# A change to a kernel

A Trainium2 kernel in raw Bass. Each change is traced through the code before it is run; then its result is given, and at the end why.

## The inputs

From the reference program:

~~~python
kernel_name = 'mk_gnn_resnorm_d2_gnn_r8_73b5a0'
~~~

The reference program's inputs, by name, type and shape:

~~~text
x: float32 [12500, 128]
src: int32 [200000]
dst: int32 [200000]
L0_gnn_W_heads: float32 [8, 128, 64]
L0_gnn_a_heads: float32 [8, 128]
L0_gnn_gamma_h: float32 [8, 64]
L0_gnn_beta_h: float32 [8, 64]
L0_gnn_W_out: float32 [512, 128]
L0_gnn_a_out: float32 [256]
L0_gnn_gamma_o: float32 [128]
L0_gnn_beta_o: float32 [128]
L0_gnn_W_res: float32 [128, 128]
L0_gnn_b_res: float32 [128]
L1_gnn_Wl0: float32 [128, 128]
L1_gnn_Wr0: float32 [128, 128]
L1_gnn_b0: float32 [128]
L1_gnn_g0: float32 [128]
L1_gnn_be0: float32 [128]
L1_gnn_rm0: float32 [128]
L1_gnn_rv0: float32 [128]
L1_gnn_Wl1: float32 [128, 128]
L1_gnn_Wr1: float32 [128, 128]
L1_gnn_b1: float32 [128]
L1_gnn_g1: float32 [128]
L1_gnn_be1: float32 [128]
L1_gnn_rm1: float32 [128]
L1_gnn_rv1: float32 [128]
~~~

## The kernel

This version passes the check below. Parts that the changes do not touch are left out, as marked.

~~~python
from contextlib import ExitStack
import numpy as np
import concourse.bass as bass
from concourse import mybir
F32 = mybir.dt.float32
I32 = mybir.dt.int32
I16 = mybir.dt.int16
BF16 = mybir.dt.bfloat16
ALU = mybir.AluOpType
ACT = mybir.ActivationFunctionType
AX = mybir.AxisListType.X
ds = bass.ds
N = 12500
E = 200000
D = 128
H = 8
DH = 64
NP_ = 125
NT = N // NP_
TC = 4
CH = TC * NP_
NC = N // CH
EP = 125
ET = E // EP
TH = 8
PAIRS = TH // 2
SB = ET // (2 * TH)
NPAIR = ET // 2
WIN = 22
NS = 5
SN = N // NS
NV = NS + 1
WHOLE = NS
SW = SN + WIN
NW = N + WIN
HP = H // 2
NFC = SN // CH
# ... lines 38 to 41 left out
SLOPE = 0.2
BN_EPS = 1e-5
LN_EPS = 1e-5
DEN_EPS = 1e-10
TINY = 1.2e-38
BIG = 1e30
class Links:
    def __init__(self, eng, sem, base=0):
        self.eng, self.sem, self.base, self.k = eng, sem, base, 0
    def __call__(self, ins):
        self.k += 1
        ins.then_inc(self.sem, 1)
        self.eng.wait_ge(self.sem, self.base + self.k)
def by_chunk(eng, *stages):
    with eng.Fori(0, NC // 2) as i:
        for stage in stages:
            for u in range(2):
                stage(i * 2, u)
    for stage in stages[:len(stages) * (NC % 2)]:
        stage(NC - 1, 0)
def gnn_kernel(nc, x, src_t, dst_t, dst, W_heads, a_heads, gamma_h, beta_h, W_out, a_out, gamma_o, beta_o,
               W_res, b_res, Wl0, Wr0, b0, g0, be0, rm0, rv0, Wl1, Wr1, b1, g1, be1, rm1, rv1, out):
    ctx = ExitStack()
    with ctx:
        def sb(name, shape, dt=F32):
            return ctx.enter_context(nc.sbuf_tensor(name, shape, dt))
        def psb(name, shape):
            return ctx.enter_context(nc.psum_tensor(name, shape, F32))
        def part(buf, p, at, *dims):
            n = int(np.prod(dims))
            names = "abc"[:len(dims)]
            v = buf[0:p, at:at + n]
            if len(dims) == 1:
                return v
            return v.rearrange(f"p ({' '.join(names)}) -> p {' '.join(names)}", **dict(zip(names, dims)))
        def sem(name):
            return ctx.enter_context(nc.semaphore(name))
        def dram(name, shape, dt=F32):
            return nc.dram_tensor(name, shape, dt).ap()
# ... lines 81 to 91 left out
        acc = sb("acc", [128, H * SW])
        den = sb("den", [3 * H, NW])
# ... lines 94 to 115 left out
        smax = sb("smax", [EP, TH, H])
# ... lines 117 to 120 left out
        ident = sb("ident", [128, 128])
# ... lines 122 to 124 left out
        zeros = sb("zeros", [128, 128])
# ... lines 126 to 151 left out
        col1 = sb("col1", [128, 2 * H])
        amax = sb("amax", [128, H])
        a8 = sb("a8", [H, 1])
        t8 = sb("t8", [H, H])
        nsc = part(acc, NP_, 0, NT, 2 * H)
# ... lines 157 to 169 left out
        NCAND = 2 * NS + NV
# ... lines 171 to 192 left out
        p_den = psc[:, 2, :]
# ... lines 194 to 196 left out
        alone = sem("alone")
# ... lines 198 to 206 left out
        mx_part = sem("mx_part")
        mx_t = sem("mx_t")
# ... lines 209 to 230 left out
        dve_w = sem("dve_w")
        dve_r = sem("dve_r")
        fl_ps = sem("fl_ps")
        fl_sb = sem("fl_sb")
        fl_out = [sem(f"fl_out{i}") for i in range(2)]
        fl_free = sem("fl_free")
        rng_done = sem("rng_done")
        def phase_sems(name, plain, primed=()):
            S = {k: sem(f"{name}_{k}") for k in tuple(plain) + tuple(primed)}
            S["primed"] = [S[k] for k in primed]
            return S
        n_x = phase_sems("n_x", ("in0", "in1", "xps", "row", "out0", "out1"), ("xsb", "mps", "msb", "stored"))
        n_bn = phase_sems("n_bn", ("in0", "in1", "bc"), ("row", "stat"))
        n_msg = phase_sems("n_msg", ("in0", "in1", "bc", "out0", "out1"), ("nrm", "mps", "row", "msb", "stored"))
        n_gn = phase_sems("n_gn", ("bc",), ("row",))
        n_den = [phase_sems(f"n_d{k}", ("cp", "dif", "ex", "parts", "rs"), ("ps", "dn", "tps", "rt")) for k in range(3)]
        n_fin = [phase_sems(f"n_f{k}", ("in0", "in1", "xps", "acp", "var", "std", "row", "own_a", "own_b", "out0", "out1"),
                            ("xsb", "mps", "msb", "stored")) for k in range(3)]
        block = ctx.enter_context(nc.Block())
        ENGINES = 5
        def phase_end(eng, k):
            eng.drain().then_inc(phase, 1)
            eng.wait_ge(phase, ENGINES * k)
        def node_ranges(eng, spec, run, after=None):
            def rounds(s0, v, lo, hi):
                longest = eng.value_load(lohi[0:1, ds(v + 2 * NS, 1)], min_val=1, max_val=N)
                with eng.Fori(0, longest, WIN) as w0:
                    run(s0, v, lo, hi, w0)
            if spec["parts"]:
                with eng.Fori(0, NS) as s:
                    lo = eng.value_load(lohi[0:1, ds(s + NS, 1)], min_val=0, max_val=SB - 1)
                    hi = eng.value_load(lohi[0:1, ds(s, 1)], min_val=1, max_val=SB)
                    rounds(s * SN, s, lo, hi)
                    if after:
                        after(s)
            else:
                rounds(0, WHOLE, 0, SB)
        def halves(eng, lo, hi, nxt, front, main):
            front(lo, 0, True)
            with eng.Fori(lo, hi) as b:
                main(b, 0, lambda: front(b, 1, False))
                eng.reg_mov(nxt, b + 1)
                eng.reg_alu(nxt, nxt, SB - 1, ALU.min)
                ahead = eng.snap(nxt, min_val=0, max_val=SB - 1)
                main(b, 1, lambda: front(ahead, 0, False))
        MAX_ROUNDS = NS * (SN // WIN + 1) + 3 * (N // WIN + 1)
        MAX_BLOCKS = (SB + 1) * MAX_ROUNDS
        MAX_HALVES = 2 * MAX_BLOCKS
        def count(eng, reg, most):
            eng.reg_add(reg, reg, 1)
            return eng.snap(reg, min_val=1, max_val=most)
        def value(eng, reg, most=MAX_HALVES):
            return eng.snap(reg, min_val=1, max_val=most)
# ... lines 284 to 287 left out
        def acc_view(spec):
            return acc8 if spec["heads"] == H else acc[:, 0:NW].rearrange("p (h n) -> p h n", h=1)
        def sums(q, h):
            return psa[:, q, 0:h * WIN]
        NCHUNK = HP * NFC
        def rows_of(table, c):
            return table[ds(c * CH, CH), :].rearrange("(t p) w -> p t w", p=NP_)
        def pool_pass(eng, spec, ni, nk):
# ... lines 296 to 310 left out
            node_ranges(eng, spec, run)
        def pool_store(eng, S, primed, src, table, width):
            def store(e, u):
                eng.wait_ge(S["row"], e + (u + 1 + primed))
                eng.dma_start(rows_of(table, e + u), src[:, u, :, 0:width]).then_inc(S[f"out{u}"], 16)
            def stored(e, u):
                eng.wait_ge(S[f"out{u}"], e * 8 + 16)
                eng.sem_inc(S["stored"], 1)
            by_chunk(eng, store, stored)
        @block.gpsimd
        def _(eng):
# ... lines 322 to 325 left out
            eng.memset(ones[:, :], 1.0).then_inc(cst, 1)
            eng.memset(zeros[:, :], 0.0).then_inc(cst, 1)
            link(eng.memset(ident[:, :], 0.0))
            link(eng.memset(sel[:, :, :], 0.0))
# ... lines 330 to 339 left out
            eng.iota(iota_w[:, :], pattern=[[1, WIN]], base=0, channel_multiplier=0,
                     allow_small_or_imprecise_dtypes=True).then_inc(cst, 1)
            eng.iota(pidx[:, 0:1], pattern=[[0, 1]], base=1, channel_multiplier=1,
                     allow_small_or_imprecise_dtypes=True).then_inc(cst, 1)
            eng.iota(pidx[:, 1:2], pattern=[[0, 1]], base=SB, channel_multiplier=-1,
                     allow_small_or_imprecise_dtypes=True).then_inc(cst, 1)
            eng.sem_inc(adx_ready, 2)
            eng.sem_inc(sums_ps, 2 * PAIRS)
# ... lines 348 to 378 left out
        def sp_pass(eng, spec, regs, bases):
            nb, ni, nf, nxt = regs
            k = spec.get("k")
            def load_idx(half, block_):
                eng.dma_start(idx[:, half * TH:half * TH + TH],
                              src_t[:, ds(block_ * (2 * TH) + half * TH, TH)]).then_inc(idx_in[half], 16)
            def run(s0, v, lo, hi, w0):
                def front(blk, half, first):
                    if not spec["weighted"]:
                        return
                    f = count(eng, nf, MAX_HALVES)
                    eng.load(bases, baser[0:1, ds(v * NPAIR + blk * (2 * PAIRS) + half * PAIRS, PAIRS)])
                    eng.wait_ge(adx_ready, f + 1 if first else f)
                    for q in range(PAIRS):
                        eng.reg_add(bases[q], bases[q], w0)
                        eng.reg_alu(bases[q], bases[q], spec["cols"], ALU.min)
                        at = eng.snap(bases[q], min_val=0, max_val=spec["cols"])
                        eng.dma_start(adw[:, half, q, 0:k], spec["window"][:, ds(at + s0, WIN), :]).then_inc(adw_in[half], 16)
                def main(blk, half, next_front):
                    if half == 0:
                        count(eng, nb, MAX_BLOCKS)
                        eng.reg_add(ni, ni, 1)
                    next_front()
                    eng.reg_mov(nxt[1], blk + 1)
                    eng.reg_alu(nxt[1], nxt[1], SB - 1, ALU.min)
                    eng.wait_ge(rows_in[half], value(eng, nb) * (16 * TH))
                    load_idx(half, eng.snap(nxt[1], min_val=0, max_val=SB - 1))
# ... lines 406 to 412 left out
            def after(s):
                for i in range(NCHUNK):
                    p, ck, u = i % HP, i // HP, i % 2
                    eng.wait_ge(fl_sb, s * NCHUNK + (i + 1 + 2))
                    eng.dma_start(y1_d[p, :, ds(s * SN + ck * CH, CH)], stg[:, u, :]).then_inc(fl_out[u], 16)
                    for k in ([i - 1] if i else []) + ([i] if i == NCHUNK - 1 else []):
                        eng.wait_ge(fl_out[k % 2], s * (16 * NCHUNK // 2) + 16 * (k // 2 + 1))
                        eng.sem_inc(fl_free, 1)
            node_ranges(eng, spec, run, after)
        def sp_node(eng, S, first, second=None):
            def load(e, u):
                eng.wait_ge(S["stored"], e + (u + 1))
                eng.dma_start(xt[:, u, :, :], rows_of(first, e + u)).then_inc(S[f"in{u}"], 16)
                if second is not None:
                    eng.dma_start(ht[:, u, :, :], rows_of(second, e + u)).then_inc(S[f"in{u}"], 16)
            by_chunk(eng, load)
        def chunk(src, at):
            return src[:, :, ds(at, CH)].rearrange("c p n -> p c n")
        @block.sync
        def _(eng):
# ... lines 433 to 438 left out
            def load(dst_, src_, **kw):
                eng.dma_start(dst_, src_, **kw).then_inc(sp_in, 16)
                n_in[0] += 1
            def store(dst_, src_):
                eng.dma_start(dst_, src_).then_inc(sp_out, 16)
                n_out[0] += 1
            def store_windows(table, k):
                for r in range(3):
                    store(table[r, 0:N, :].rearrange("(t p) c -> p t c", p=NP_), nw3[:, :, r * k:(r + 1) * k])
                    store(table[r, N:NW, :], nw3[0:WIN, 0, r * k:(r + 1) * k])
# ... lines 449 to 476 left out
            def load_chunk(e, u):
                eng.wait_ge(n_bn["stat"], e + (u + 1))
                eng.dma_start(y1[:, u, :, :], chunk(y1_d, (e + u) * CH)).then_inc(n_bn[f"in{u}"], 16)
# ... lines 480 to 482 left out
            def load_again(e, u):
                eng.wait_ge(n_msg["mps"], e + (u + 1))
                eng.dma_start(y1[:, u, :, :], chunk(y1_d, (e + u) * CH)).then_inc(n_msg[f"in{u}"], 16)
# ... lines 486 to 501 left out
            def sage_weights(Wl, Wr, vectors):
                load(w_a[:, :], Wl)
                load(w_b[:, :], Wr)
                for i, vec in enumerate(vectors):
                    load(vrow[:, i, :], vec.rearrange("(o n) -> o n", o=1).to_broadcast([128, D]))
                eng.wait_ge(sp_in, 16 * n_in[0])
# ... lines 508 to 518 left out
        LOADS_T = 16 * 13
# ... lines 520 to 523 left out
        def act_pass(eng, spec, nf, nm, nxt):
            h = spec["heads"]
            def front(blk, half, first):
                f = count(eng, nf, MAX_HALVES)
                eng.wait_ge(oht_ps, f)
                eng.activation(oht[:, :, :], p_oht[0:3 * WIN, :, 0:EP], ACT.Copy).then_inc(oht_sb, 1)
            def main(blk, half, next_front):
                m = count(eng, nm, MAX_HALVES)
                eng.wait_ge(exp_arg, m)
                eng.activation(wgt[:, half, :, 0:h], s_d[:, :, 0:h], ACT.Exp).then_inc(wgt_ready, 1)
                next_front()
            def after(s):
                for i in range(NCHUNK):
                    u = i % 2
                    eng.wait_ge(fl_ps, s * NCHUNK + (i + 1))
                    eng.wait_ge(fl_free, s * NCHUNK + (i + 1))
                    eng.activation(stg[:, u, :], psa[:, u, 0:CH], ACT.Copy).then_inc(fl_sb, 1)
            node_ranges(eng, spec, lambda s0, v, lo, hi, w0: halves(eng, lo, hi, nxt, front, main), after)
        def act_den(eng, S, h):
            def copy(e, u):
                eng.wait_ge(S["ps"], e + (u + 1))
                eng.activation(dslot[0:h, u, :], den[0:h, ds((e + u) * CH, CH)], ACT.Copy).then_inc(S["cp"], 1)
            by_chunk(eng, copy)
        def act_reciprocals(eng, S, h):
            eng.wait_ge(S["dif"], 1)
            eng.activation(rest[:, 0:NT * h], rest[:, 0:NT * h], ACT.Exp, scale=-1.0).then_inc(S["ex"], 1)
            eng.wait_ge(S["parts"], 1)
            def chunk_parts(e, u):
                eng.wait_ge(S["tps"], e + (u + 1))
                eng.activation(rslot[:, u, :, 0:3 * h], rparts[:, ds((e + u) * TC, TC), 0:3 * h],
                               ACT.Copy).then_inc(S["rs"], 1)
            def turned(e, u):
                eng.wait_ge(S["tps"], e + (u + 3))
                eng.activation(recT[0:3 * h, ds((e + u) * CH, CH)].rearrange("p (t n) -> p t n", t=TC),
                               p_turn[u][0:3 * h, 0:TC, 0:NP_], ACT.Copy).then_inc(S["rt"], 1)
            by_chunk(eng, chunk_parts, turned)
        def act_node(eng, S, affine, norm):
            def copies(e, u):
                eng.wait_ge(S["mps"], e + (u + 1))
                cols = acc[:, ds((e + u) * CH, CH)]
                if affine:
                    ins = eng.activation(aT[:, u, :], cols, ACT.Identity, bias=shf[:, 0:1], scale=scl[:, 0:1])
                else:
                    ins = eng.activation(aT[:, u, :], cols, ACT.Copy)
                ins.then_inc(S["acp"], 1)
                eng.wait_ge(S["xps"], e + (u + 1))
                eng.activation(xT[:, u, :], psc[:, u, 0:CH], ACT.Copy).then_inc(S["xsb"], 1)
            def deviation(e, u):
                eng.wait_ge(S["var"], e + (u + 1))
                eng.activation(lnr[:, u, :], lnr[:, u, :], ACT.Sqrt).then_inc(S["std"], 1)
            by_chunk(eng, copies, *([deviation] if norm else []))
        def act_sqrt(eng, ap, k):
            eng.wait_ge(sqrt_arg, k)
            eng.activation(ap, ap, ACT.Sqrt).then_inc(sqrt_done, 1)
        @block.scalar
        def _(eng):
# ... lines 580 to 583 left out
            eng.activation(identb[:, :], ident[:, :], ACT.Copy)
            eng.activation(selb[:, :, :], sel[:, :, :], ACT.Copy)
            eng.activation(onesb[:, :], ones[0:3, 0:128], ACT.Copy)
            phase_end(eng, 1)
            S = n_x
            def copy_x(e, u):
                eng.wait_ge(S["mps"], e + (u + 1))
                eng.wait_ge(S["xps"], e + (u + 1))
                eng.activation(xT[:, u, :], psc[:, u, 0:CH], ACT.Copy).then_inc(S["xsb"], 1)
            by_chunk(eng, copy_x)
            phase_end(eng, 2)
            act_pass(eng, G0, nf, nm, nxt)
            phase_end(eng, 3)
            act_den(eng, n_den[0], H)
            act_reciprocals(eng, n_den[0], H)
            act_sqrt(eng, scl[:, :], 1)
            phase_end(eng, 4)
            S = n_msg
            def copy_rows(e, u):
                eng.wait_ge(S["mps"], e + (u + 3))
                eng.wait_ge(S["stored"], e + (u + 1))
                products = psa[0:NP_, 2 * u:2 * u + 2, 0:2 * (D + 2)].rearrange("p a (b k) -> p a b k", b=2)
                eng.activation(nsc[:, ds((e + u) * TC, TC), 0:2].rearrange("p (a b) k -> p a b k", a=2),
                               products[:, :, :, D:D + 2], ACT.Copy).then_inc(S["msb"], 1)
                eng.activation(rowb[:, u, :, 0:D + 1].rearrange("p (a b) k -> p a b k", a=2),
                               products[:, :, :, 0:D + 1], ACT.Copy).then_inc(S["row"], 1)
            by_chunk(eng, copy_rows)
            phase_end(eng, 5)
            act_pass(eng, G1, nf, nm, nxt)
            phase_end(eng, 6)
            act_den(eng, n_den[1], 1)
            act_reciprocals(eng, n_den[1], 1)
            act_sqrt(eng, scl[:, 0:1], 2)
            phase_end(eng, 7)
            act_node(eng, n_fin[0], True, True)
            phase_end(eng, 8)
            phase_end(eng, 9)
            act_den(eng, n_den[2], 1)
            act_sqrt(eng, vrow[:, 4, :], 3)
            phase_end(eng, 10)
            act_node(eng, n_fin[1], False, False)
            phase_end(eng, 11)
            phase_end(eng, 12)
            act_sqrt(eng, vrow[:, 4, :], 4)
            phase_end(eng, 13)
            act_node(eng, n_fin[2], False, True)
            phase_end(eng, 14)
        nwins = []
        def pe_pass(eng, spec, regs):
            nb, nf, nm, nk, nxt = regs
            h, k = spec["heads"], spec.get("k")
            def front(blk, half, first):
                count(eng, nf, MAX_HALVES)
                if not spec["weighted"]:
                    return
                eng.wait_ge(ohb_ready, value(eng, nf))
                for j in range(TH):
                    last = eng.transpose(p_oht[0:3 * WIN, j, 0:EP], ohb[:, half, j, :], identb[0:EP, 0:EP])
                last.then_inc(oht_ps, 1)
                if first:
                    scores(half)
            def scores(half):
                f = value(eng, nf)
                eng.wait_ge(oht_sb, f)
                count(eng, nwins[half], MAX_HALVES)
                eng.wait_ge(adw_in[half], value(eng, nwins[half]) * (16 * PAIRS))
                for j in range(TH):
                    last = eng.matmul(p_adx[0:EP, j * k:(j + 1) * k], oht[:, j, :], adw[:, half, j // 2, 0:k],
                                      start=True, stop=True)
                last.then_inc(adx_ready, 1)
# ... lines 654 to 682 left out
            def after(s):
                eng.wait_ge(rng_done, s + 1)
                for i in range(NCHUNK):
                    p, ck, u = i % HP, i // HP, i % 2
                    eng.wait_ge(fl_sb, s * NCHUNK + (i + 1))
                    for r in range(2):
                        last = eng.matmul(psa[:, u, 0:CH], wz[:, 2 * p + r, :],
                                          acc8[:, 2 * p + r, ck * CH:(ck + 1) * CH], start=(r == 0), stop=(r == 1))
                    last.then_inc(fl_ps, 1)
                eng.wait_ge(fl_sb, (s + 1) * NCHUNK + 2)
            def run(s0, v, lo, hi, w0):
                kk = count(eng, nk, MAX_HALVES)
                eng.wait_ge(sums_used, kk * PAIRS + PAIRS)
                if spec["count"]:
                    eng.matmul(p_dens[1][0:h, 0:PAIRS * WIN], zeros[:, 0:h], ones[:, 0:PAIRS * WIN],
                               start=True, stop=True)
                for q in range(PAIRS):
                    eng.matmul(sums(q, h), zeros[:, :], ones[:, 0:h * WIN], start=True, stop=True).then_inc(sums_ps, 1)
                halves(eng, lo, hi, nxt, front, main)
            node_ranges(eng, spec, run, after)
        def pe_max(eng, h, k):
            eng.wait_ge(mx_part, k)
            eng.transpose(p_den[0:h, 0:EP], col1[0:EP, 0:h], ident[0:EP, 0:EP]).then_inc(mx_t, 1)
            eng.wait_ge(mx_diag, k)
            eng.matmul(p_adx[:, 0:h], ones[0:h, 0:128], t8[0:h, 0:h], start=True, stop=True).then_inc(mx_bc, 1)
        def pe_den(eng, S, h):
            def turn(e, u):
                eng.wait_ge(S["dn"], e + (u + 1))
                eng.wait_ge(S["cp"], e + (u + 1))
                eng.sem_inc(alone, 1)
                for t in range(TC):
                    last = eng.transpose(psa[0:NP_, u, t * h:(t + 1) * h], dslot[0:h, u, t * NP_:(t + 1) * NP_],
                                         ident[0:h, 0:h])
                last.then_inc(S["ps"], 1)
            by_chunk(eng, turn)
        def pe_reciprocals(eng, S, h):
            def turn(e, u):
                eng.wait_ge(S["rt"], e + (u + 1))
                eng.wait_ge(S["rs"], e + (u + 1))
                for t in range(TC):
                    last = eng.transpose(p_turn[u][0:3 * h, t, 0:NP_], rslot[:, u, t, 0:3 * h], identb[0:NP_, 0:NP_])
                last.then_inc(S["tps"], 1)
            by_chunk(eng, turn)
            eng.wait_ge(S["rt"], NC + 2)
            eng.sem_inc(alone, 1)
        def pe_transpose(eng, S, tile, loads):
            def stage(e, u):
                eng.wait_ge(S[f"in{u}"], e * (8 * loads) + 16 * loads)
                eng.wait_ge(S["xsb"], e + (u + 1))
                for t in range(TC):
                    last = eng.transpose(psc[:, u, t * NP_:(t + 1) * NP_], tile[:, u, t, :], ident[0:NP_, 0:NP_])
                last.then_inc(S["xps"], 1)
            return stage
        def pe_node(eng, S, tile, loads, left_w, right_w, bias, split):
            def products(e, u):
                eng.wait_ge(S["msb"], e + (u + 1))
                eng.wait_ge(S["acp"], e + (u + 1))
                eng.wait_ge(S["xsb"], e + (u + 3))
                for t in range(TC):
                    o = psa[0:NP_, u, t * D:(t + 1) * D]
                    cols = slice(t * NP_, (t + 1) * NP_)
                    left_o = psa[0:NP_, 2 + u, t * D:(t + 1) * D] if split else o
                    eng.matmul(left_o, aT[:, u, cols], left_w, start=True, stop=split)
                    eng.matmul(o, xT[:, u, cols], right_w, start=split, stop=False)
                    last = eng.matmul(o, ones[0:1, 0:NP_], bias, start=False, stop=True)
                last.then_inc(S["mps"], 1)
            by_chunk(eng, pe_transpose(eng, S, tile, loads), products)
        @block.tensor
        def _(eng):
# ... lines 752 to 756 left out
            eng.wait_ge(cand_ready, 1)
            eng.transpose(p_den[0:NCAND, 0:SB], cand[:, :], ident[0:SB, 0:SB]).then_inc(cand_t, 1)
            eng.wait_ge(lh_col, 1)
            eng.matmul(p_adx[0:1, 0:NCAND], ccol[:, 0:1], ident[0:NCAND, 0:NCAND], start=True, stop=True).then_inc(lh_row, 1)
            phase_end(eng, 1)
            S = n_x
            def node_scores(e, u):
                eng.wait_ge(S["msb"], e + (u + 1))
                eng.wait_ge(S["xsb"], e + (u + 3))
                for t in range(TC):
                    last = eng.matmul(psa[0:NP_, u, t * 2 * H:(t + 1) * 2 * H], xT[:, u, t * NP_:(t + 1) * NP_],
                                      wa[:, :], start=True, stop=True)
                last.then_inc(S["mps"], 1)
            by_chunk(eng, pe_transpose(eng, S, xt, 1), node_scores)
            eng.wait_ge(S["xsb"], NC + 2)
            pe_max(eng, H, 1)
            phase_end(eng, 2)
            pe_pass(eng, G0, regs)
            phase_end(eng, 3)
            pe_max(eng, H, 2)
            pe_den(eng, n_den[0], H)
            pe_reciprocals(eng, n_den[0], H)
            def spread_chunk(banks, e, u):
                for p in range(HP):
                    last = eng.matmul(banks[:, p, 0:CH], selb[:, p, :], recT[:, ds((e + u) * CH, CH)],
                                      start=True, stop=True)
                return last
            def spread_heads(e, u):
                eng.wait_ge(n_bn["row"], e + (u + 1))
                spread_chunk((psa, psc)[u], e, u).then_inc(n_bn["bc"], 1)
# ... lines 787 to 792 left out
            S = n_msg
            def spread_again(e, u):
                eng.wait_ge(S["nrm"], e + (u + 2))
                spread_chunk(psc, e, u).then_inc(S["bc"], 1)
            def messages(e, u):
                eng.wait_ge(S["nrm"], e + (u + 3))
                eng.wait_ge(S["row"], e + (u + 1))
                for t in range(TC):
                    o = psa[0:NP_, 2 * u + t // 2, (t % 2) * (D + 2):(t % 2 + 1) * (D + 2)]
                    for p in range(HP):
                        eng.matmul(o, y1[:, u, p, t * NP_:(t + 1) * NP_], wob[:, p, :], start=(p == 0), stop=False)
                    last = eng.matmul(o, ones[0:1, 0:NP_], brow[:, :], start=False, stop=True)
                last.then_inc(S["mps"], 1)
            by_chunk(eng, spread_again, messages)
            pe_max(eng, 1, 3)
            phase_end(eng, 5)
            pe_pass(eng, G1, regs)
            phase_end(eng, 6)
            pe_max(eng, 1, 4)
            pe_den(eng, n_den[1], 1)
            pe_reciprocals(eng, n_den[1], 1)
            def spread_row(e, u):
                eng.wait_ge(n_gn["row"], e + (u + 1))
                eng.matmul(psa[:, u, 0:CH], onesb[:, :], recT[0:3, ds((e + u) * CH, CH)],
                           start=True, stop=True).then_inc(n_gn["bc"], 1)
            by_chunk(eng, spread_row)
            phase_end(eng, 7)
            pe_node(eng, n_fin[0], xt, 1, ident[:, :], w_a[:, :], bres[:, :], False)
            phase_end(eng, 8)
            pe_pass(eng, S0, regs)
# ... lines 823 to 833 left out
            def __init__(self, eng, sem_, reg):
                self.eng, self.sem, self.reg, self.k = eng, sem_, reg, 0
                self.base = eng.snap(reg, min_val=0, max_val=16 * MAX_HALVES)
            def __call__(self, ins):
                self.k += 1
                ins.then_inc(self.sem, 1)
                self.eng.wait_ge(self.sem, self.base + self.k)
            def end(self):
                self.eng.reg_add(self.reg, self.reg, self.k)
        def dve_pass(eng, spec, regs, bases):
# ... lines 844 to 846 left out
            def pairs(ap):
                return ap.rearrange("p (q i) -> p q i", i=2)
            def run(s0, v, lo, hi, w0):
                def base_at(blk, half):
                    return ds(v * NPAIR + blk * (2 * PAIRS) + half * PAIRS, PAIRS)
# ... lines 852 to 895 left out
                    def weighted_onehots(q):
                        if q == 0:
                            eng.wait_ge(wgt_ready, m)
                        two = slice(2 * q, 2 * q + 2)
                        eng.tensor_tensor(rhs[:, half, two, 0:h * WIN].rearrange("p t (h j) -> p t h j", h=h),
                                          oh[:, half, two, :].unsqueeze(2).to_broadcast([EP, 2, h, WIN]),
                                          wgt[:, half, two, 0:h].unsqueeze(3).to_broadcast([EP, 2, h, WIN]),
                                          ALU.mult).then_inc(rhs_ready, 1)
                    add_sums(1 - half, weighted_onehots)
                    set_bases(blk, half)
                def set_bases(blk, half):
                    eng.load(bases, baser[0:1, base_at(blk, half)])
                    for q in range(PAIRS):
                        eng.reg_add(bases[q], bases[q], w0)
                        eng.reg_alu(bases[q], bases[q], spec["cols"], ALU.min)
                def add_sums(half, before=None):
                    kk = count(eng, nk, MAX_HALVES)
                    link = DynLinks(eng, dve_w, nl)
# ... lines 914 to 934 left out
            def after(s):
                link = Links(eng, dve_r, s * (NCHUNK + 3))
                link(eng.tensor_scalar(s1col[:, :], s1col[:, :], float(SN), None, ALU.add))
                link(eng.memset(roff[:, :], 0.0))
                eng.sem_inc(rng_done, 1)
                for i in range(NCHUNK):
                    p, ck = i % HP, i // HP
                    eng.wait_ge(fl_ps, s * NCHUNK + (i + 1))
                    end = SW if ck == NFC - 1 else (ck + 1) * CH
                    link(eng.memset(acc8[:, 2 * p:2 * p + 2, ck * CH:end], 0.0))
                link(eng.tensor_scalar(den[0:H, ds(s * SN + SN, WIN)], ones[0:H, 0:WIN], 0.0, None, ALU.mult))
                eng.sem_inc(alone, 1)
            node_ranges(eng, spec, run, after)
        @block.vector
        def _(eng):
            regs = [eng.alloc_register(f"{n}_dve") for n in ("nb", "nf", "nm", "nk", "nxt", "nl")]
            bases = [eng.alloc_register(f"base_dve{q}") for q in range(PAIRS)]
            for r in regs:
                eng.reg_mov(r, 0)
            link = Links(eng, dve_l)
            ts, tt = eng.tensor_scalar, eng.tensor_tensor
            def dve_max(h, src, k):
                eng.tensor_reduce(col1[0:EP, 0:h], src.rearrange("p m h -> p h m"), axis=AX, op=ALU.max).then_inc(mx_part, 1)
                eng.wait_ge(mx_t, k)
                link(eng.tensor_reduce(a8[0:h, :], p_den[0:h, 0:EP], axis=AX, op=ALU.max))
                ts(t8[0:h, 0:h], ident[0:h, 0:h], a8[0:h, 0:1], None, ALU.mult).then_inc(mx_diag, 1)
                eng.wait_ge(mx_bc, k)
                link(eng.tensor_copy(amax[:, 0:h], p_adx[:, 0:h]))
            def window_rows(h):
                sc, k = nsc[:, :, h:2 * h], 2 * h + 1
                link(tt(nlr[:, :, 0:h], sc, amax[0:NP_, 0:h].unsqueeze(1).to_broadcast([NP_, NT, h]), ALU.add))
                link(eng.scalar_tensor_tensor(nwin[:, :, h:2 * h], nlr[:, :, 0:h], SLOPE, nlr[:, :, 0:h], ALU.mult, ALU.max))
                link(eng.tensor_copy(nwin[:, :, 0:h], sc))
                link(eng.tensor_copy(bnode[:, 0:NT * h].rearrange("p (t h) -> p t h", h=h), nwin[:, :, h:2 * h]))
                link(eng.memset(nwin[:, :, 2 * h:2 * h + 1], 1.0))
                rest = nwin[:, :, 0:k]
                for r in range(3):
                    link(eng.tensor_copy(nw3[:, :, r * k:(r + 1) * k], rest))
                    if r < 2:
                        link(tt(nres[:, :, 0:k], rest, nw3[:, :, r * k:(r + 1) * k], ALU.subtract))
                        rest = nres[:, :, 0:k]
                eng.sem_inc(win_ready, 1)
            def clear_sums(cols_den):
                link(eng.memset(acc[:, :], 0.0))
                if cols_den:
                    link(eng.memset(den[:, :], 0.0))
            eng.wait_ge(cst, 8)
            eng.wait_ge(sp_in, LOADS_1)
            link(eng.tensor_copy(dstf[:, :], dsti))
            link(eng.tensor_copy(pairs_f, pairs_i))
            by_pair = pairs_f.rearrange("p (q n) -> p q n", n=2 * EP)
            link(eng.tensor_reduce(gmin[:, :], by_pair, axis=AX, op=ALU.min))
            link(eng.tensor_reduce(gmax[:, :], by_pair, axis=AX, op=ALU.max))
            for v in range(NV):
                s0, s1 = (0, N) if v == WHOLE else (v * SN, (v + 1) * SN)
                link(ts(tb_b[:, v, :], gmin[:, :], float(s0), float(s1), ALU.max, ALU.min))
                link(ts(tb_r[:, v, :], tb_b[:, v, :], float(-s0), None, ALU.add))
                link(ts(tb_e[:, v, :], gmax[:, :], float(s1 - 1), None, ALU.min))
# ... lines 993 to 1006 left out
            eng.wait_ge(cand_t, 1)
            eng.tensor_reduce(ccol[:, :], p_den[0:NCAND, 0:SB], axis=AX, op=ALU.max).then_inc(lh_col, 1)
            eng.wait_ge(lh_row, 1)
            link(eng.tensor_copy(lh[:, :], p_adx[0:1, 0:NCAND]))
# ... lines 1011 to 1023 left out
            for r in range(2):
                pv = prod.rearrange("p (c j) -> p c j", c=HP)
                link(tt(pv, woa[:, :, 0:D], ao_bc[:, r, :].unsqueeze(1).to_broadcast([128, HP, D]), ALU.mult))
                link(eng.tensor_reduce(woa[:, :, D + r], pv, axis=AX, op=ALU.add))
            link(eng.memset(smax[:, :, :], -BIG))
            link(eng.memset(s1col[:, :], float(SN)))
            link(eng.memset(roff[:, :], 0.0))
            eng.wait_ge(sp_in, LOADS_T)
            link(eng.tensor_copy(basef[:, :, :].rearrange("p v q -> p (v q)"), basei))
            phase_end(eng, 1)
            S = n_x
            def score_rows(e, u):
                eng.wait_ge(S[f"in{u}"], e * 8 + 16)
                eng.tensor_copy(rowb[:, u, :, 0:D], xt[:, u, :, :])
                eng.wait_ge(S["mps"], e + (u + 3))
                sc = psa[0:NP_, u, 0:TC * 2 * H].rearrange("p (t k) -> p t k", t=TC)
                eng.tensor_copy(rowb[:, u, :, D:D + H], sc[:, :, 0:H]).then_inc(S["row"], 1)
                eng.tensor_copy(nsc[:, ds((e + u) * TC, TC), :], sc).then_inc(S["msb"], 1)
            by_chunk(eng, score_rows)
            eng.wait_ge(S["msb"], NC + 2)
            dve_max(H, nsc[:, :, 0:H], 1)
            window_rows(H)
            phase_end(eng, 2)
            clear_sums(True)
            dve_pass(eng, G0, regs, bases)
            phase_end(eng, 3)
            dve_max(H, smax[:, :, :], 2)
            def denominators(S, h):
                def keep(e, u):
                    eng.wait_ge(S["ps"], e + (u + 3))
                    ts(dnode[:, ds((e + u) * (TC * h), TC * h)], psa[0:NP_, u, 0:TC * h], 1.0, None,
                       ALU.mult).then_inc(S["dn"], 1)
                by_chunk(eng, keep)
                eng.wait_ge(S["dn"], NC + 2)
                eng.sem_inc(alone, 1)
            def reciprocals(S, h, loads):
                def by_node(buf):
                    return buf[:, 0:NT * h].rearrange("p (t h) -> p t h", h=h)
                eng.wait_ge(sp_in, loads)
                link(tt(by_node(rest), by_node(bnode), amax[0:NP_, 0:h].unsqueeze(1).to_broadcast([NP_, NT, h]),
                        ALU.subtract))
                eng.sem_inc(S["dif"], 1)
                eng.wait_ge(S["ex"], 1)
                dn = dnode[:, 0:NT * h]
                link(eng.scalar_tensor_tensor(dn, rest[:, 0:NT * h], DEN_EPS, dn, ALU.mult, ALU.add))
                link(ts(dn, dn, TINY, None, ALU.max))
                link(eng.reciprocal(dn, dn))
                left = by_node(dnode)
                for r in range(3):
                    part_r = rparts[:, :, r * h:(r + 1) * h]
                    link(eng.tensor_copy(part_r, left))
                    if r < 2:
                        link(tt(by_node(rest), left, part_r, ALU.subtract))
                        left = by_node(rest)
                eng.sem_inc(S["parts"], 1)
            denominators(n_den[0], H)
            reciprocals(n_den[0], H, LOADS_4)
            def normalise_heads(e, u):
                S = n_bn
                eng.wait_ge(S[f"in{u}"], e * 8 + 16)
                eng.wait_ge(S["bc"], e + (u + 1))
                yv = y1[:, u, :, :]
                tt(yv, yv, (psa, psc)[u][:, :, 0:CH], ALU.mult).then_inc(S["row"], 1)
                eng.wait_ge(S["row"], e + (u + 3))
                for p in range(HP):
                    last = eng.bn_stats(stats[:, p, ds(e + u, 1), :].rearrange("p o k -> p (o k)"), y1[:, u, p, :])
                last.then_inc(S["stat"], 1)
# ... lines 1091 to 1094 left out
            def inverse_sqrt(out_, var, eps, k):
                link(ts(out_, var, eps, None, ALU.add))
                eng.sem_inc(sqrt_arg, 1)
                eng.wait_ge(sqrt_done, k)
                link(eng.reciprocal(out_, out_))
            def batch_norm(n, gamma, beta, k):
                for p in range(n):
                    link(eng.bn_aggr(mv[:, p, :], stats[:, p, :, :].rearrange("p c k -> p (c k)")))
                inverse_sqrt(scl[:, 0:n], mv[:, 0:n, 1], BN_EPS, k)
                link(tt(scl[:, 0:n], scl[:, 0:n], gamma, ALU.mult))
                link(tt(shf[:, 0:n], mv[:, 0:n, 0], scl[:, 0:n], ALU.mult))
                link(tt(shf[:, 0:n], beta, shf[:, 0:n], ALU.subtract))
# ... lines 1107 to 1110 left out
            eng.wait_ge(bias_ps, 1)
            link(eng.tensor_copy(brow[:, :], p_den[0:1, 0:D + 2]))
            phase_end(eng, 4)
            S = n_msg
            def normalise_again(e, u):
                eng.wait_ge(S[f"in{u}"], e * 8 + 16)
                eng.wait_ge(S["bc"], e + (u + 1))
                yv = y1[:, u, :, :]
                tt(yv, yv, psc[:, :, 0:CH], ALU.mult).then_inc(S["nrm"], 1)
            by_chunk(eng, normalise_again)
            eng.wait_ge(S["msb"], NC + 2)
            dve_max(1, nsc[:, :, 0:1], 3)
            window_rows(1)
            phase_end(eng, 5)
            clear_sums(True)
            link(eng.memset(smax[:, :, :], -BIG))
            link(eng.memset(s1col[:, :], float(N)))
            link(eng.memset(roff[:, :], 0.0))
            dve_pass(eng, G1, regs, bases)
            phase_end(eng, 6)
            dve_max(1, smax[:, :, 0:1], 4)
            denominators(n_den[1], 1)
            reciprocals(n_den[1], 1, LOADS_7)
            def normalise(e, u):
                S = n_gn
                eng.wait_ge(S["bc"], e + (u + 1))
                cols = acc[:, ds((e + u) * CH, CH)]
                tt(cols, cols, psa[:, u, 0:CH], ALU.mult).then_inc(S["row"], 1)
                eng.wait_ge(S["row"], e + (u + 3))
                eng.bn_stats(stats[:, 0, ds(e + u, 1), :].rearrange("p o k -> p (o k)"), cols)
# ... lines 1141 to 1146 left out
            def product(bank):
                return psa[0:NP_, bank, 0:TC * D].rearrange("p (t n) -> p t n", t=TC)
            def means_and_rest(own, e, u):
                z = zt[:, u, :, :]
                own(tt(z, product(2 + u), rcnt[:, ds((e + u) * TC, TC)].unsqueeze(2).to_broadcast([NP_, TC, D]), ALU.mult))
                own(tt(z, z, product(u), ALU.add))
            def layer_norm(S, split):
                def centre(e, u):
                    own = Links(eng, S["own_a"], (e + u) * (6 if split else 4))
                    eng.wait_ge(S["mps"], e + (u + 3))
                    eng.wait_ge(S["stored"], e + (u + 1))
                    z = zt[:, u, :, :]
                    if split:
                        means_and_rest(own, e, u)
                    own(tt(z, z if split else product(u), xt[:, u, :, :], ALU.add))
                    eng.sem_inc(S["msb"], 1)
                    for t in range(TC):
                        last = eng.bn_stats(lnst[:, u, t, :], zt[:, u, t, :])
                    own(last)
                    eng.sem_inc(alone, 1)
                    for t in range(TC):
                        last = eng.bn_aggr(lnmv[:, u, t, :], lnst[:, u, t, :])
                    own(last)
                    own(ts(lnr[:, u, :], lnmv[:, u, :, 1], LN_EPS, None, ALU.add))
                    eng.sem_inc(S["var"], 1)
                def scale(e, u):
                    own = Links(eng, S["own_b"], (e + u) * 2)
                    eng.wait_ge(S["std"], e + (u + 1))
                    own(eng.reciprocal(lnr[:, u, :], lnr[:, u, :]))
                    for t in range(TC):
                        z = zt[:, u, t, :]
                        last = ts(z, z, lnmv[:, u, t, 0:1], lnr[:, u, t:t + 1], ALU.subtract, ALU.mult)
                    own(last)
                    eng.sem_inc(S["row"], 1)
                by_chunk(eng, centre, scale)
            layer_norm(n_fin[0], False)
            phase_end(eng, 8)
            clear_sums(True)
            link(eng.memset(roff[:, :], 0.0))
            dve_pass(eng, S0, regs, bases)
            phase_end(eng, 9)
            def fold(loads, k):
                eng.wait_ge(sp_in, loads)
                b_, g_, be_, rm_, rv_ = (vrow[:, i, :] for i in range(5))
                inverse_sqrt(rv_, rv_, BN_EPS, k)
                link(tt(g_, g_, rv_, ALU.mult))
                link(tt(w_a[:, :], w_a[:, :], g_, ALU.mult))
                link(tt(w_b[:, :], w_b[:, :], g_, ALU.mult))
                link(tt(b_, b_, rm_, ALU.subtract))
                link(tt(b_, b_, g_, ALU.mult))
                link(tt(brow[:, 0:D], b_[0:1, :], be_[0:1, :], ALU.add))
# ... lines 1198 to 1202 left out
            S = n_fin[1]
            def relu(e, u):
                eng.wait_ge(S["mps"], e + (u + 3))
                eng.wait_ge(S["stored"], e + (u + 1))
                own = Links(eng, S["own_a"], (e + u) * 2)
                means_and_rest(own, e, u)
                eng.sem_inc(S["msb"], 1)
                ts(zt[:, u, :, :], zt[:, u, :, :], 0.0, None, ALU.max).then_inc(S["row"], 1)
            by_chunk(eng, relu)
            phase_end(eng, 11)
            clear_sums(False)
            link(eng.memset(roff[:, :], 0.0))
            dve_pass(eng, S1, regs, bases)
            phase_end(eng, 12)
            fold(LOADS_13, 4)
            phase_end(eng, 13)
            layer_norm(n_fin[2], True)
            phase_end(eng, 14)
def kernel(x, src, dst, **weights):
    import concourse.bacc as bacc
    from concourse.bass_utils import run_bass_kernel_spmd
    def by_tile(a):
        return np.ascontiguousarray(np.asarray(a).reshape(ET, EP).T)
    w = {k.split("gnn_")[0] + k.split("gnn_")[1]: np.asarray(v) for k, v in weights.items()}
    arrays = {
        "x": np.asarray(x), "src_t": by_tile(src), "dst_t": by_tile(dst), "dst": np.asarray(dst),
        "W_heads": w["L0_W_heads"], "a_heads": w["L0_a_heads"], "gamma_h": w["L0_gamma_h"], "beta_h": w["L0_beta_h"],
        "W_out": w["L0_W_out"], "a_out": w["L0_a_out"], "gamma_o": w["L0_gamma_o"], "beta_o": w["L0_beta_o"],
        "W_res": w["L0_W_res"], "b_res": w["L0_b_res"],
    }
    for i in range(2):
        arrays[f"Wl{i}"] = w[f"L1_Wl{i}"].T
        arrays[f"Wr{i}"] = w[f"L1_Wr{i}"].T
        for k in ("b", "g", "be", "rm", "rv"):
            arrays[f"{k}{i}"] = w[f"L1_{k}{i}"]
    nc = bacc.Bacc("TRN2", target_bir_lowering=False, num_devices=1)
    feeds, args = {}, {}
    for name, a in arrays.items():
        a = np.ascontiguousarray(a)
        feeds[f"in_{name}"] = a
        args[name] = nc.dram_tensor(f"in_{name}", a.shape, mybir.dt.from_np(a.dtype), kind="ExternalInput").ap()
    args["out"] = nc.dram_tensor("out_0", (N, D), F32, kind="ExternalOutput").ap()
    gnn_kernel(nc, **args)
    return run_bass_kernel_spmd(nc, [feeds], core_ids=[0]).results[0]["out_0"]
~~~

## The check

Each version is built for the chip and then run in the instruction-level simulator with its race detector on. The run must end, and the outputs must be finite and agree with the reference within bounds. A version can fail by a data race, a semaphore race, a deadlock, NaN or inf, wrong values, a read of memory that it has not written, or a refusal by the build. The simulator fills memory that was never written with NaN and refuses most reads of bytes that still belong to an earlier tile.

## Change 1, to the kernel above

~~~diff
--- before.py
+++ after.py
@@ -20,11 +20,12 @@
 TC = 4
 CH = TC * NP_
 NC = N // CH
-EP = 125
-ET = E // EP
+EP = 128
 TH = 8
 PAIRS = TH // 2
-SB = ET // (2 * TH)
+SB = -(-E // (2 * TH * EP))
+ET = SB * 2 * TH
+NOWHERE = 2 * N
 NPAIR = ET // 2
 WIN = 22
 NS = 5
@@ -234,6 +235,7 @@
         fl_sb = sem("fl_sb")
         fl_out = [sem(f"fl_out{i}") for i in range(2)]
         fl_free = sem("fl_free")
+        den_clear = sem("den_clear")
         rng_done = sem("rng_done")
         def phase_sems(name, plain, primed=()):
             S = {k: sem(f"{name}_{k}") for k in tuple(plain) + tuple(primed)}
@@ -421,7 +423,7 @@
             node_ranges(eng, spec, run, after)
         def sp_node(eng, S, first, second=None):
             def load(e, u):
-                eng.wait_ge(S["stored"], e + (u + 1))
+                eng.wait_ge(S["msb"], e + (u + 1))
                 eng.dma_start(xt[:, u, :, :], rows_of(first, e + u)).then_inc(S[f"in{u}"], 16)
                 if second is not None:
                     eng.dma_start(ht[:, u, :, :], rows_of(second, e + u)).then_inc(S[f"in{u}"], 16)
@@ -539,6 +541,8 @@
                     eng.wait_ge(fl_free, s * NCHUNK + (i + 1))
                     eng.activation(stg[:, u, :], psa[:, u, 0:CH], ACT.Copy).then_inc(fl_sb, 1)
             node_ranges(eng, spec, lambda s0, v, lo, hi, w0: halves(eng, lo, hi, nxt, front, main), after)
+        def act_clear(eng, h):
+            eng.activation(den[0:h, :], zeros[0:h, 0:1].to_broadcast([h, NW]), ACT.Copy).then_inc(den_clear, 1)
         def act_den(eng, S, h):
             def copy(e, u):
                 eng.wait_ge(S["ps"], e + (u + 1))
@@ -592,6 +596,7 @@
                 eng.activation(xT[:, u, :], psc[:, u, 0:CH], ACT.Copy).then_inc(S["xsb"], 1)
             by_chunk(eng, copy_x)
             phase_end(eng, 2)
+            act_clear(eng, H)
             act_pass(eng, G0, nf, nm, nxt)
             phase_end(eng, 3)
             act_den(eng, n_den[0], H)
@@ -609,6 +614,7 @@
                                products[:, :, :, 0:D + 1], ACT.Copy).then_inc(S["row"], 1)
             by_chunk(eng, copy_rows)
             phase_end(eng, 5)
+            act_clear(eng, 1)
             act_pass(eng, G1, nf, nm, nxt)
             phase_end(eng, 6)
             act_den(eng, n_den[1], 1)
@@ -617,6 +623,7 @@
             phase_end(eng, 7)
             act_node(eng, n_fin[0], True, True)
             phase_end(eng, 8)
+            act_clear(eng, 1)
             phase_end(eng, 9)
             act_den(eng, n_den[2], 1)
             act_sqrt(eng, vrow[:, 4, :], 3)
@@ -700,9 +707,9 @@
                     eng.matmul(sums(q, h), zeros[:, :], ones[:, 0:h * WIN], start=True, stop=True).then_inc(sums_ps, 1)
                 halves(eng, lo, hi, nxt, front, main)
             node_ranges(eng, spec, run, after)
-        def pe_max(eng, h, k):
+        def pe_max(eng, h, k, parts):
             eng.wait_ge(mx_part, k)
-            eng.transpose(p_den[0:h, 0:EP], col1[0:EP, 0:h], ident[0:EP, 0:EP]).then_inc(mx_t, 1)
+            eng.transpose(p_den[0:h, 0:parts], col1[0:parts, 0:h], ident[0:parts, 0:parts]).then_inc(mx_t, 1)
             eng.wait_ge(mx_diag, k)
             eng.matmul(p_adx[:, 0:h], ones[0:h, 0:128], t8[0:h, 0:h], start=True, stop=True).then_inc(mx_bc, 1)
         def pe_den(eng, S, h):
@@ -769,11 +776,11 @@
                 last.then_inc(S["mps"], 1)
             by_chunk(eng, pe_transpose(eng, S, xt, 1), node_scores)
             eng.wait_ge(S["xsb"], NC + 2)
-            pe_max(eng, H, 1)
+            pe_max(eng, H, 1, NP_)
             phase_end(eng, 2)
             pe_pass(eng, G0, regs)
             phase_end(eng, 3)
-            pe_max(eng, H, 2)
+            pe_max(eng, H, 2, EP)
             pe_den(eng, n_den[0], H)
             pe_reciprocals(eng, n_den[0], H)
             def spread_chunk(banks, e, u):
@@ -804,11 +811,11 @@
                     last = eng.matmul(o, ones[0:1, 0:NP_], brow[:, :], start=False, stop=True)
                 last.then_inc(S["mps"], 1)
             by_chunk(eng, spread_again, messages)
-            pe_max(eng, 1, 3)
+            pe_max(eng, 1, 3, NP_)
             phase_end(eng, 5)
             pe_pass(eng, G1, regs)
             phase_end(eng, 6)
-            pe_max(eng, 1, 4)
+            pe_max(eng, 1, 4, EP)
             pe_den(eng, n_den[1], 1)
             pe_reciprocals(eng, n_den[1], 1)
             def spread_row(e, u):
@@ -953,10 +960,10 @@
                 eng.reg_mov(r, 0)
             link = Links(eng, dve_l)
             ts, tt = eng.tensor_scalar, eng.tensor_tensor
-            def dve_max(h, src, k):
-                eng.tensor_reduce(col1[0:EP, 0:h], src.rearrange("p m h -> p h m"), axis=AX, op=ALU.max).then_inc(mx_part, 1)
+            def dve_max(h, src, k, parts):
+                eng.tensor_reduce(col1[0:parts, 0:h], src.rearrange("p m h -> p h m"), axis=AX, op=ALU.max).then_inc(mx_part, 1)
                 eng.wait_ge(mx_t, k)
-                link(eng.tensor_reduce(a8[0:h, :], p_den[0:h, 0:EP], axis=AX, op=ALU.max))
+                link(eng.tensor_reduce(a8[0:h, :], p_den[0:h, 0:parts], axis=AX, op=ALU.max))
                 ts(t8[0:h, 0:h], ident[0:h, 0:h], a8[0:h, 0:1], None, ALU.mult).then_inc(mx_diag, 1)
                 eng.wait_ge(mx_bc, k)
                 link(eng.tensor_copy(amax[:, 0:h], p_adx[:, 0:h]))
@@ -974,10 +981,11 @@
                         link(tt(nres[:, :, 0:k], rest, nw3[:, :, r * k:(r + 1) * k], ALU.subtract))
                         rest = nres[:, :, 0:k]
                 eng.sem_inc(win_ready, 1)
-            def clear_sums(cols_den):
-                link(eng.memset(acc[:, :], 0.0))
-                if cols_den:
-                    link(eng.memset(den[:, :], 0.0))
+            def clear_sums(columns, k=None):
+                link(eng.memset(acc[:, 0:columns], 0.0))
+                if k:
+                    eng.wait_ge(den_clear, k)
+                    eng.sem_inc(alone, 1)
             eng.wait_ge(cst, 8)
             eng.wait_ge(sp_in, LOADS_1)
             link(eng.tensor_copy(dstf[:, :], dsti))
@@ -1041,13 +1049,13 @@
                 eng.tensor_copy(nsc[:, ds((e + u) * TC, TC), :], sc).then_inc(S["msb"], 1)
             by_chunk(eng, score_rows)
             eng.wait_ge(S["msb"], NC + 2)
-            dve_max(H, nsc[:, :, 0:H], 1)
+            dve_max(H, nsc[:, :, 0:H], 1, NP_)
             window_rows(H)
             phase_end(eng, 2)
-            clear_sums(True)
+            clear_sums(H * SW, 1)
             dve_pass(eng, G0, regs, bases)
             phase_end(eng, 3)
-            dve_max(H, smax[:, :, :], 2)
+            dve_max(H, smax[:, :, :], 2, EP)
             def denominators(S, h):
                 def keep(e, u):
                     eng.wait_ge(S["ps"], e + (u + 3))
@@ -1119,16 +1127,16 @@
                 tt(yv, yv, psc[:, :, 0:CH], ALU.mult).then_inc(S["nrm"], 1)
             by_chunk(eng, normalise_again)
             eng.wait_ge(S["msb"], NC + 2)
-            dve_max(1, nsc[:, :, 0:1], 3)
+            dve_max(1, nsc[:, :, 0:1], 3, NP_)
             window_rows(1)
             phase_end(eng, 5)
-            clear_sums(True)
+            clear_sums(NW, 2)
             link(eng.memset(smax[:, :, :], -BIG))
             link(eng.memset(s1col[:, :], float(N)))
             link(eng.memset(roff[:, :], 0.0))
             dve_pass(eng, G1, regs, bases)
             phase_end(eng, 6)
-            dve_max(1, smax[:, :, 0:1], 4)
+            dve_max(1, smax[:, :, 0:1], 4, EP)
             denominators(n_den[1], 1)
             reciprocals(n_den[1], 1, LOADS_7)
             def normalise(e, u):
@@ -1181,7 +1189,7 @@
                 by_chunk(eng, centre, scale)
             layer_norm(n_fin[0], False)
             phase_end(eng, 8)
-            clear_sums(True)
+            clear_sums(NW, 3)
             link(eng.memset(roff[:, :], 0.0))
             dve_pass(eng, S0, regs, bases)
             phase_end(eng, 9)
@@ -1210,7 +1218,7 @@
                 ts(zt[:, u, :, :], zt[:, u, :, :], 0.0, None, ALU.max).then_inc(S["row"], 1)
             by_chunk(eng, relu)
             phase_end(eng, 11)
-            clear_sums(False)
+            clear_sums(NW)
             link(eng.memset(roff[:, :], 0.0))
             dve_pass(eng, S1, regs, bases)
             phase_end(eng, 12)
@@ -1221,11 +1229,14 @@
 def kernel(x, src, dst, **weights):
     import concourse.bacc as bacc
     from concourse.bass_utils import run_bass_kernel_spmd
+    def whole_blocks(a, filler):
+        return np.pad(np.asarray(a), (0, ET * EP - E), constant_values=filler)
     def by_tile(a):
-        return np.ascontiguousarray(np.asarray(a).reshape(ET, EP).T)
+        return np.ascontiguousarray(a.reshape(ET, EP).T)
+    src, dst = whole_blocks(src, 0), whole_blocks(dst, NOWHERE)
     w = {k.split("gnn_")[0] + k.split("gnn_")[1]: np.asarray(v) for k, v in weights.items()}
     arrays = {
-        "x": np.asarray(x), "src_t": by_tile(src), "dst_t": by_tile(dst), "dst": np.asarray(dst),
+        "x": np.asarray(x), "src_t": by_tile(src), "dst_t": by_tile(dst), "dst": dst,
         "W_heads": w["L0_W_heads"], "a_heads": w["L0_a_heads"], "gamma_h": w["L0_gamma_h"], "beta_h": w["L0_beta_h"],
         "W_out": w["L0_W_out"], "a_out": w["L0_a_out"], "gamma_o": w["L0_gamma_o"], "beta_o": w["L0_beta_o"],
         "W_res": w["L0_W_res"], "b_res": w["L0_b_res"],
~~~

### Trace

1. The hunks, in order.
 - Constants: `EP` 125→128; `SB` = ceil(200000/2048) = 98 (was 100); `ET` = 98·16 = 1568 (was 1600); `NPAIR` = 784; new `NOWHERE` = 25000.
 - New semaphore `den_clear`.
 - `sp_node.load`: the wait before refilling `xt[:, u]` (and `ht[:, u]`) moves from `S["stored"]` to `S["msb"]`.
 - New `act_clear`: ScalarE writes `den[0:h, :]` from broadcast `zeros`; calls after phases 2, 5 and 8.
 - `pe_max` and `dve_max` take `parts` (NP_ for `nsc`, EP for `smax`).
 - `clear_sums(columns, k)`: memset of `acc[:, 0:columns]`, then a wait on `den_clear`.
 - Host: `src` padded with 0 and `dst` with 25000, to 200704 edges.

2. Constants and padding. 1568·128 = 200704, so there are 704 padded edges: tile 1562 is half padded and tiles 1563 to 1567 are wholly padded. Can a padded edge land on a node? For a wholly padded pair, `tb_b` clamps gmin to s1 and `tb_e` clamps gmax to s1−1, so its printed range is empty. For the mixed pair gmin is a real node and gmax becomes N−1, which extends its range at most to the end of the nodes. 25000 is beyond every node and every window start. The one-hot lines are left out (`run`, `front`, `main`). Printed loads clamp with `SB - 1`, which follows the new SB. The declarations of the EP-wide tensors are partly left out, so their widths are not judged; `smax` is `[EP, TH, H]` and `ident` is 128×128, enough for `ident[0:parts, 0:parts]` with parts = 128.

3. `dve_max` and `pe_max`. `nsc` has NP_ = 125 partitions and call numbers 1 and 3 pass NP_ on both engines; `smax` has 128 and calls 2 and 4 pass EP on both. So `col1[0:parts]` is fully written before its transpose, and p_den[0:h, 0:parts] is fully written before its reduce. The pairs agree.

4. `act_clear`. The source is `zeros[0:h, 0:1]`, broadcast to 12522 elements, below ScalarE's 64K SBUF limit. `zeros` is written by GpSimd before phase 1. `den_clear` has one incrementer, ScalarE, and reaches 1, 2, 3; `clear_sums` waits 1, 2, 3. Earlier accesses to `den` lie behind `phase_end(2)`, `(5)` and `(8)`, each a drain plus a wait on all five engines. Is some row above h read before it is written? `act_den` reads `den[0:h]`, and `after` writes `den[0:H]`; the accumulation lines are left out. The reads of `act_den` stay inside the cleared rows.

5. `clear_sums(NW)`. G0 uses H·SW = 8·2522 = 20176 columns and clears them all. The single-head view is `acc[:, 0:NW]`, and later node phases read at most column 12500. The smaller memset covers those.

6. `sp_node`, the moved wait. First question: is `xt[:, u]` free when `msb` arrives? `msb` is primed in `n_x` and in `n_fin`; with the two primed counts, load 0 needs 1, load 1 needs 2, load 2 needs 3, which is chunk 0's own `msb`. In `score_rows`, that increment is on the copy to `nsc`, after `S["mps"]` was waited at e+u+3; node_scores wait for xsb, which follows the transposes. The DVE's own read of `xt` precedes in its strict FIFO queue. In `layer_norm`, `sem_inc(S["msb"])` follows the linked add that reads `xt`. In `relu`, it follows `mps`. So `xt` itself is safe.

7. Second question: what else did `stored` protect? `stored` is raised by `pool_store` after `wait_ge(S[f"out{u}"], e * 8 + 16)`, that is, after the output DMA has finished reading the source slot. Writers of those source slots:
 - `copy_rows` (n_msg): has its own `wait_ge(S["stored"], e + (u + 1))`.
 - `centre` and `relu`: both have their own `stored` wait before writing `zt`.
 - `score_rows` (n_x): waits only `S[f"in{u}"]`, then runs `eng.tensor_copy(rowb[:, u, :, 0:D], xt[:, u, :, :])`; later it waits `mps`. No `stored` wait appears.

8. Chunk by chunk in n_x, slot u = 0. Chunk 0: DVE writes `rowb[:, 0]` and increments `row`; Pool's `store` then issues the DMA of `rowb[:, 0]` to the table. DVE's next instruction increments `msb` to 3. Before the change, the load of chunk 2 needed `stored` ≥ 3, so in0 = 32 implied that this DMA had ended. After it, the load needs only `msb` ≥ 3. Then in0 reaches 32 and DVE overwrites `rowb[:, 0, :, 0:D]` with chunk 2.

9. Could another chain close it? `mps` is waited after that write, so it cannot help. PE's `node_scores` waits `msb` and `xsb`; ScalarE's `copy_x` waits `mps` and `xps`. None waits `out0` or `stored`. The load and the store are two DMAs; the Trainium skill's DMA page says completions are not ordered between DMAs, and only the full semaphore count shows that data has moved. The second `rowb` write, columns D:D+H, is just as bare. The same holds at chunks 4, 6 up to 24, and in slot 1.

10. The calls `sp_node` and `pool_store` for n_x are among lines left out. Yet `n_x` declares in0, in1, out0, out1, row and primed `stored`; `row` is incremented by the `rowb` write, and the printed loaders of other phases use n_bn and n_msg. The printed helpers fit only that use.

11. Weighing. Padding, maxima and clears trace through on the printed lines. The fault is in the first node phase, before any edge pass: a DVE write of `rowb[:, u]` unordered with the store DMA reading it, on every schedule without a happens-before edge. A race detector is expected to report it; wrong table rows would be only a later consequence.

Verdict before the run: it fails with a data race (chance of passing: 5 in 100).

### Result

The version failed with a data race.

~~~text
RaceCondition: Single-core race (core 0)
WRITE(acc) without proper synchronization with prior op READ(acc) that updates n_x_out0 to 16, but this WRITE only waited on n_x_out0 >= 0. The prior op is SDMA packets on SWDGE queue 0 (qPoolDynamic) engines 0,1,2,3,4 (#0 on engine 0).
Prior Instruction I-149 :  PL DMACopy out=[dt.float32@t_gat0_set:R[Pool_tmp_147][[136, 125], [17000, 4], [1, 136]], R64[Pool_bcreg1_lo:Pool_bcreg1_hi]] in=[dt.float32@acc_set+14592:[[20176, 125], [136, 4], [1, 136]], R64[Pool_bcreg1_lo:Pool_bcreg1_hi]] queue=qPoolDynamic mode=Copy oob_is_err=True cce_op=AluOpType.bypass single_packet=False ant_dge_precooked=False  update:S[n_x_out0]+=16
Current Instruction I-4606 : DVE TensorCopy wait:S[n_x_in0]>=R[DVE_tmp_4603] out=[dt.float32@acc_set+14592:[[20176, 125], [136, 4], [1, 128]]] in=[dt.float32@acc_set+12544:[[20176, 125], [1, 512]]] 
~~~

## Trying a fix

Steps 7 and 8 found this: prior I-149 is Pool's store, raising `n_x_out0` to 16, and current I-4606 the `rowb` overwrite, ordered after `n_x_out0 >= 0` only. `score_rows` needs its own `stored` wait, as `copy_rows`, `centre` and `relu` have; `sp_node` keeps its `msb` wait.

~~~diff
--- before.py
+++ after.py
@@ -1043,4 +1043,5 @@
             def score_rows(e, u):
                 eng.wait_ge(S[f"in{u}"], e * 8 + 16)
+                eng.wait_ge(S["stored"], e + (u + 1))
                 eng.tensor_copy(rowb[:, u, :, 0:D], xt[:, u, :, :])
                 eng.wait_ge(S["mps"], e + (u + 3))
~~~

Chunk 2 of `score_rows` now waits for `stored` at 3: two primed counts plus Pool's increment after `out0` reaches 16. Pool needs only `row` of chunks 0 and 1 for that, which DVE raised earlier, so no cycle forms; later pairs repeat this. The remaining risk is a second fault in later phases, where the first run never arrived: padded edges through left-out lines, rows cleared in `den`, or buffers sharing `acc`. Chance of passing: 80 in 100.

The patched version passed the check.

The pass confirms that `score_rows` lacked the order, and in the simulator it bears out the first change's padding, clears and maxima, though no run tested those hunks alone; the patched version was not run on a chip. The wait cures the fault: each `rowb` slot waits for its own earlier store and no later one. It holds DVE back from that overwrite on, and loads still start on `msb`. That `stored` starts at two rests on lines left out; the printed `stored` waits of `copy_rows` fit it.

## Why change 1 failed

In the passing kernel the order was transitive: `sp_node` refilled `xt[:, u]` only after `stored`, so the DVE wait on `in0` or `in1` also proved that the earlier store from the same `rowb` slot had ended.

The deciding rule is that a write must be ordered after every prior read of the same bytes, directly or through a chain. For a read by a DMA, the Trainium skill's DMA page adds that only the full completion increment shows that the data has moved. A chip is exposed too: a late store could put the later chunk's rows into the table. Not run.

The trace in hindsight. The verdict was right. Steps 7 to 9 decided it, and they hold: `score_rows` was the one printed writer of a stored slot with no `stored` wait ahead of it on its engine (`scale` follows the one in `centre`).

One sentence of step 5 is false: later node phases do read `acc` past column 12500. The message has the copy's source, `xt`, at `acc_set+12544`, and `centre` reads `xt`. The step's conclusion stands for `xt`, because a load fills it before it is read.

Step 10 inferred the left-out `n_x` calls; the message settles the store, with `n_x_out0` on Pool's DMA, while the load by `sp_node` stays inferred, from its wait being the only printed change that touches this order. Step 2 left the one-hot lines open; the patched version keeps the padding unchanged, so its pass settles them for the simulator, as it does the clears and maxima of steps 3 to 5.

To carry over. When a wait is moved to an earlier semaphore, list every buffer the old wait protected through later waits, and check that each writer of a buffer still being stored is ordered after the store's completion, by its own wait or through a chain that remains.
